# A change to a kernel

A Trainium2 kernel in raw Bass. Each change is traced through the code before it is run; then its result is given, and at the end why.

## The inputs

From the reference program:

~~~python
kernel_name = 'mk_xattn_seq_d2_seqx_r2_b4c051'
~~~

The reference program's inputs, by name, type and shape:

~~~text
x: float32 [4, 1024, 512]
ctx_1024: float32 [4, 64, 512]
L0_xattn_Wq_s: float32 [16, 512, 32]
L0_xattn_bq_s: float32 [16, 32]
L0_xattn_Wk_s: float32 [16, 512, 32]
L0_xattn_bk_s: float32 [16, 32]
L0_xattn_Wv_s: float32 [16, 512, 32]
L0_xattn_bv_s: float32 [16, 32]
L0_xattn_W1: float32 [512, 512]
L0_xattn_b1: float32 [512]
L0_xattn_g1: float32 [512]
L0_xattn_be1: float32 [512]
L0_xattn_Wq_c: float32 [16, 512, 32]
L0_xattn_bq_c: float32 [16, 32]
L0_xattn_Wk_c: float32 [16, 512, 32]
L0_xattn_bk_c: float32 [16, 32]
L0_xattn_Wv_c: float32 [16, 512, 32]
L0_xattn_bv_c: float32 [16, 32]
L0_xattn_W2: float32 [512, 512]
L0_xattn_b2: float32 [512]
L0_xattn_g2: float32 [512]
L0_xattn_be2: float32 [512]
L0_xattn_g3: float32 [512]
L0_xattn_be3: float32 [512]
L0_xattn_Wf1: float32 [512, 2048]
L0_xattn_bf1: float32 [2048]
L0_xattn_Wf2: float32 [2048, 512]
L0_xattn_bf2: float32 [512]
L1_xattn_Wt: float32 [512, 512]
L1_xattn_bt: float32 [512]
L1_xattn_Wv: float32 [512, 512]
L1_xattn_bv: float32 [512]
L1_xattn_Wg: float32 [512, 1024]
L1_xattn_bg: float32 [512]
L1_xattn_gamma: float32 [512]
L1_xattn_beta: float32 [512]
~~~

## The kernel

This version passes the check below. Parts that the changes do not touch are left out, as marked.

~~~python
import numpy as np
import concourse.bass as bass
from concourse import mybir
from contextlib import ExitStack
F32 = mybir.dt.float32
F32R = mybir.dt.float32r
BF16 = mybir.dt.bfloat16
ALU = mybir.AluOpType
ACT = mybir.ActivationFunctionType
AX = mybir.AxisListType.X
NB, T, C, H, DH = 4, 1024, 512, 16, 32
S = 64
KT = 4
EPS = 1e-5
SCALE = 1.0 / (DH ** -0.5)
NEG = -1e30
COLS = (("g1", 4), ("be1", 4), ("g2", 4), ("be2", 4), ("g3", 4), ("be3", 4), ("bq_s", 4), ("bk_s", 4), ("bv_s", 4),
        ("bq_c", 4), ("bk_c", 4), ("bf1", 16), ("bt", 4), ("bv1", 4))
class Signal:
    def __init__(self, sem, base=0):
        self.sem, self.base = sem, base
    def again(self, n):
        return Signal(self.sem, self.base + n)
# ... lines 24 to 26 left out
    def wait_ge(self, signal, n):
        n += signal.base
        if self.passed.get(id(signal.sem), 0) < n:
            self.passed[id(signal.sem)] = n
            self.e.wait_ge(signal.sem, n)
class Space:
    pass
# ... lines 34 to 60 left out
    e.matmul(dst, lh, rh, start=start, stop=False)
    e.matmul(dst, lh, rl, start=False, stop=False)
    return e.matmul(dst, ll, rh, start=False, stop=stop)
# ... lines 64 to 79 left out
def ln_times(b, qt, ld, lnT):
    d = 0.7 * (lnT - ld)
    out = [(ld, ("ld", b, qt))] + [(ld + (0.4 + 0.1 * i) * d, ("st", b, qt, i)) for i in range(2)]
    out += [(ld + 0.6 * d, ("va", b, qt)), (ld + 0.9 * d, ("rs", b, qt))]
    out += [(ld + (1.1 + 0.1 * i) * d, ("nm", b, qt, i)) for i in range(2)]
    for kp in range(2):
        at = lnT + 0.05 * kp
        out += [(at, ("lnT", b, qt, kp)), (at + 0.01, ("lnh", b, qt, kp)), (at + 0.03, ("lnl", b, qt, kp))]
    return out
def proj_times(g, c2, wq, start, end):
    out = [(start + (end - start) * k / 4, ("pj", g, c2, wq, k)) for k in range(KT)]
    return out + [(end, ("pjh", g, c2, wq)), (end + 0.03, ("pjl", g, c2, wq))]
# ... lines 92 to 101 left out
def attn_steps(g, c2):
# ... lines 103 to 108 left out
                yield ("pv", g, c2, j - 1), 800 * (512 - max(0, 128 * (j - 1 - 4 * c2))) / 512
# ... lines 110 to 132 stand in the diff
            at = (g - 1.8, g - 1.6, g - 1.4, g - 1.2)
# ... lines 134 to 141 stand in the diff
            end = g + (1 if c2 else cut)
# ... lines 143 to 214 left out
def program(nc, A, out):
    top = ExitStack()
    with top:
        sems = {}
        def sem(name):
            if name not in sems:
                sems[name] = Signal(top.enter_context(nc.semaphore(name)))
            return sems[name]
        def sb(ctx, name, shape, dt=F32):
            return ctx.enter_context(nc.sbuf_tensor(name, shape, dt))
        psum = top.enter_context(nc.psum_tensor("psum", [128, 8, 512], F32))
        bank = [psum[:, i, :] for i in range(8)]
        dram = lambda name, shape: nc.dram_tensor(name, shape, F32, kind="Internal").ap()
# ... lines 228 to 230 left out
        wh_d, wl_d = dram("wh_d", [C, C]), dram("wl_d", [C, C])
        vp_d, wvp_d, u_d = dram("vp_d", [NB, C]), dram("wvp_d", [NB, C]), dram("u_d", [NB, C])
        rs_d = dram("rs_d", [32, 4, 512])
        gb_d, cb_d = dram("gb_d", [1, C]), dram("cb_d", [NB, 1])
        x_d = A["x"].rearrange("b t c -> (b t) c")
        out_d = out.rearrange("b t c -> (b t) c")
        ident = sb(top, "ident", [128, 128])
        identb = sb(top, "identb", [128, 128], BF16)
        mask_ts = sb(top, "mask_ts", [128, 512], BF16)
        mask_st = sb(top, "mask_st", [128, 128], BF16)
        cols = sb(top, "cols", [128, 68])
        small = sb(top, "small", [128, 2, 128])
# ... lines 243 to 246 left out
        half = sb(top, "half", [128, 8])
        col_at, n = {}, 0
        for name, width in COLS:
            col_at[name] = n
            n += width
        def col(name, k, rows=slice(0, 128)):
            return cols[rows, col_at[name] + k:col_at[name] + k + 1]
        s_half, s_const, s_identb, d_cols, s_fence = sem("s_half"), sem("s_const"), sem("s_identb"), sem("d_cols"), sem("s_fence")
# ... lines 255 to 257 left out
        def stats_dve(e, w, xs, sm, s_ds, at, s_sq, sq_at, ready):
# ... lines 259 to 276 left out
            w.wait_ge(s_ds, at + 2 * nt + 4)
            e.tensor_scalar(u, u, -0.5, 1.5, ALU.mult, ALU.add).then_inc(s_ds.sem, 1)
            w.wait_ge(s_ds, at + 2 * nt + 5)
            e.tensor_tensor(r, r, u, ALU.mult).then_inc(s_ds.sem, 1)
        def stats_act(e, w, nt, sm, s_ds, at, s_sq):
            w.wait_ge(s_ds, at + 2 * nt + 1)
# ... lines 283 to 411 stand in the diff
        for s in O1:
            if s[0] == "lnT" or (s[0] == "vm" and s[3] == 0):
                Q.useA[s if s[0] == "lnT" else s[:3]] = len(Q.useA)
            if s[0] == "pj" and s[4] == 0:
                Q.useP[s[:4]] = len(Q.useP)
            if s[0] in ("mx", "mxT"):
# ... lines 418 to 422 left out
            if s[0] == "pv":
# ... lines 424 to 429 stand in the diff
        d_sa = sem("d_sa")
        d_cmp, d_rw, d_rs = sem("d_cmp"), sem("d_rw"), sem("d_rs")
        s_ones, s_set1, s_oh, s_wh1, s_wl1 = (sem(n) for n in ("s_ones", "s_set1", "s_oh", "s_wh1", "s_wl1"))
        s_bmm, s_bw = sem("s_bmm"), sem("s_bw")
        s_ds1, s_rs1, s_nrm, s_xh1, s_xl1 = (sem(n) for n in ("s_ds1", "s_rs1", "s_nrm", "s_xh1", "s_xl1"))
# ... lines 435 to 442 left out
        def bankA(u):
            return bank[BA[u % len(BA)]]
# ... lines 445 to 460 left out
        def freeM(w, u):
            if u >= len(BM):
                kind = Q.kindM[u - len(BM)]
                if kind[0] == "mx":
# ... lines 465 to 482 stand in the diff
                        w.wait_ge(s_bmm, 1)
# ... lines 484 to 499 stand in the diff
                                    Q.stage[2 * wq + part][:, ts].bitcast(F32)).then_inc(stk(par, wq, c2).sem, 16)
                elif s[0] == "f0":
                    f = s[1]
                    w.wait_ge(s_freeS, Q.useS["fin", f] + 1)
                    e.dma_start(cmp[f % 2], Q.esum[f % 2][0][0:128:32, :]).then_inc(d_cmp.sem, 16)
# ... lines 505 to 508 left out
                elif s[0] == "f2":
# ... lines 510 to 515 stand in the diff
                    (b, gg), c2 = divmod(f // 2, 4), f % 2
                    w.wait_ge(s_rec, f + 1)
# ... lines 518 to 524 stand in the diff
                            pattern=[[-1, 4], [0, 128]], channel_multiplier=1).then_inc(s_set1.sem, 1)
            w.wait_ge(s_set1, 2)
            for s in O1:
                if s[0] == "rs":
                    _, b, qt = s
                    n, sm = 4 * b + qt, small[:, qt % 2, :]
# ... lines 531 to 534 left out
                elif s[0] == "pv" and s[3]:
                    _, g, c2, j = s
                    off = max(0, 128 * (j - 4 * c2))
                    for i in range(4):
                        at = Q.slot[g, c2, j, i]
# ... lines 540 to 545 left out
                        e.tensor_tensor(es, es, er, ALU.add).then_inc(s_add.sem, 1)
# ... lines 547 to 560 stand in the diff
                    _, b, qt, kp = s
                    u = Q.useA[s]
                    freeA(w, u)
# ... lines 564 to 570 stand in the diff
                    b, gg = divmod(g, 4)
                    u = Q.useP["pj", g, c2, wq]
                    if k == 0:
                        freeP(w, u)
                    w.wait_ge(s_wl1, 4 * wq + 4)
# ... lines 576 to 581 left out
                elif s[0] == "mx":
                    _, g, r = s
                    ti, h0, per, c0, wd, diag = MAXU[r]
                    par, u = g % 2, Q.useM[s]
# ... lines 586 to 605 left out
                elif s[0] == "vm":
                    _, b, st, k = s
# ... lines 608 to 617 left out
                elif s[0] == "sc":
                    _, g, c2, j, i = s
                    par, off, u = g % 2, max(0, 128 * (j - 4 * c2)), Q.useS[s]
                    ps = bankS(u)
                    freeS(w, u)
# ... lines 623 to 629 stand in the diff
                        t = e.matmul(ps[:, off:off + 128], identb[:], mask_st[:], start=False, stop=True)
                    t.then_inc(s_fillS.sem, 1)
                elif s[0] == "pv":
                    _, g, c2, j = s
                    gg, nj, off = g % 4, 4 * c2 + 4, max(0, 128 * (j - 4 * c2))
                    for i in range(4):
# ... lines 636 to 641 stand in the diff
                                 start=j == 0, stop=j == nj - 1).then_inc(s_pv.sem, 1)
                elif s[0] == "fin":
# ... lines 644 to 648 left out
                    for i in range(4):
                        w.wait_ge(s_add, Q.slot[g, c2, 4 * c2 + 3, i] + 1)
# ... lines 651 to 659 stand in the diff
                        e.activation(Q.W["qkv"[j]][0][:, k, :], raw1(j)[:, k, :], ACT.Identity, bias=0.0,
                                     scale=col("g1", k)).then_inc(s_wh1.sem, 1)
                elif s[0] == "lnh":
                    _, b, qt, kp = s
                    u = Q.useA["lnT", b, qt, kp]
# ... lines 665 to 670 left out
                elif s[0] == "pjh":
                    _, g, c2, wq = s
# ... lines 673 to 675 left out
                    if g:
                        w.wait_ge(stk((g - 1) % 2, wq, c2), 48 * ((g - 1) // 2 + 1))
                    e.activation(Q.stage[2 * wq][:, 512 * c2:512 * c2 + 512], bankP(u), ACT.Identity,
                                 bias=col(("bq_s", "bk_s")[wq], g % 4), scale=1.0).then_inc(s_hi.sem, 1)
                elif s[0] == "tq":
                    _, g, c2, i = s
                    u = Q.useM["mxT", g, c2]
# ... lines 683 to 688 stand in the diff
                    _, b, st = s
                    u = Q.useA["vm", b, st]
                    w.wait_ge(s_fillA, u + 1)
                    if b:
                        w.wait_ge(s_pv, Q.pv[4 * b - 1, 1, st, 3] + 1)
                    e.activation(Q.v[:, st, :], bankA(u), ACT.Copy).then_inc(s_v.sem, 1)
                elif s[0] == "sc":
# ... lines 696 to 698 left out
                    if j:
                        at = Q.slot[g, c2, j, i]
                        dst = Q.er[:, at % 8, off:512]
                        if at >= 8:
                            w.wait_ge(s_add, at - 7)
                            w.wait_ge(s_pv, Q.pv[Q.slot_of[at - 8]] + 1)
                        else:
                            w.wait_ge(s_wl1, 12)
# ... lines 707 to 713 stand in the diff
                elif s[0] == "sao":
                    _, g, c2 = s
# ... lines 716 to 736 stand in the diff
                        w.wait_ge(s_wh1, 4 * j + k + 1)
                        e.scalar_tensor_tensor(Wl[:, k, :], raw1(j)[:, k, :], col("g1", k), Wh[:, k, :].bitcast(F32),
# ... lines 739 to 752 stand in the diff
                    _, b, qt = s
                    n, sm = 4 * b + qt, small[:, qt % 2, :]
                    w.wait_ge(s_ds1, 5 * n + 4)
                    e.tensor_scalar(sm[:, 96:98], sm[:, 64:68].rearrange("p (t a) -> p t a", a=2)[:, :, 1], EPS, None,
                                    ALU.add).then_inc(s_ds1.sem, 1)
# ... lines 758 to 764 stand in the diff
                    w.wait_ge(s_xh1, 8 * b + 2 * qt + kp + 1)
                    e.tensor_tensor(xl, bankA(u).rearrange("p (k t) -> p k t", k=2), xh.bitcast(F32),
                                    ALU.subtract).then_inc(s_xl1.sem, 1)
                elif s[0] == "pjl":
# ... lines 769 to 774 stand in the diff
                    _, g, r = s
                    ti, h0, per, c0, wd, diag = MAXU[r]
                    u, mx = Q.useM[s], Q.mx[:, g % 2, :]
# ... lines 778 to 780 left out
                    at = 4 * ti + h0 if diag else 32 + 4 * (ti - 4) + h0
# ... lines 782 to 789 left out
                elif s[0] == "mxm":
                    g = s[1]
                    mx = Q.mx[:, g % 2, :]
# ... lines 793 to 873 left out
            e.dma_start(R.ct[:], A["ctxT"].rearrange("(k p) n -> p k n", p=128)).then_inc(d_ct2.sem, 16)
# ... lines 875 to 1031 left out
                        e.activation(R.ah[:, k, :], R.sx[:, k, :], ACT.Identity, bias=col("bv_s", k), scale=1.0).then_inc(s_ah.sem, 1)
# ... lines 1033 to 1040 left out
                    e.activation(R.ys[k % 2][:], bank[u % 3], ACT.Identity, bias=col("be2", k), scale=col("g2", k)).then_inc(s_y2.sem, 1)
# ... lines 1042 to 1047 left out
                    e.activation(R.qh[c % 2][:, m, :], bank[u % 3], ACT.Identity, bias=col("bq_c", m), scale=1.0).then_inc(s_qh.sem, 1)
# ... lines 1049 to 1056 left out
                                     ACT.Identity, bias=col("bk_c", m, r), scale=1.0).then_inc(s_kh.sem, 1)
# ... lines 1058 to 1094 left out
                        e.scalar_tensor_tensor(R.al[:, k, :], R.sx[:, k, :], col("bv_s", k), R.ah[:, k, :].bitcast(F32),
                                               ALU.add, ALU.subtract).then_inc(s_al.sem, 1)
# ... lines 1097 to 1123 left out
                    e.scalar_tensor_tensor(R.ql[c % 2][:, m, :], bank[u % 3], col("bq_c", m), R.qh[c % 2][:, m, :].bitcast(F32),
                                           ALU.add, ALU.subtract).then_inc(s_ql.sem, 1)
# ... lines 1126 to 1132 left out
                        e.scalar_tensor_tensor(dl, bank[5 + u % 3][r, 0:256].rearrange("p (b s) -> p b s", s=S), col("bk_c", m, r),
                                               dh.bitcast(F32), ALU.add, ALU.subtract).then_inc(s_kl.sem, 1)
# ... lines 1135 to 1178 left out
        with ExitStack() as ctx:
# ... lines 1180 to 1188 left out
            F.bfb = sb(ctx, "bfb", [128, C])
# ... lines 1190 to 1197 stand in the diff
        s_ds3, s_sq3 = [s_ds1.again(80), sem("s_ds3")], [s_rcp.again(32), sem("s_sq3")]
        s_nm3, s_bx3 = [s_nrm.again(32), sem("s_nm3")], [s_add.again(len(Q.slot)), s_pv.again(len(Q.pv))]
        s_fill3, s_y3 = [s_fillA.again(64), s_fillM.again(720)], [s_xh1.again(32), s_red.again(688)]
        s_x3, s_r3 = [s_xl1.again(32), s_tq.again(128)], [s_hi.again(64), s_freeS.again(len(Q.useS))]
        s_h3, s_out3, s_o3 = [s_lo.again(64), s_rec.again(32)], [s_fillS.again(len(Q.useS)), sem("s_out3")], [
# ... lines 1203 to 1328 left out
                                 bias=col("be3", k), scale=col("g3", k)).then_inc(s_y3[p].sem, 1)
# ... lines 1330 to 1340 left out
                                     bias=col("bf1", m), scale=1.0).then_inc(s_r3[p].sem, 1)
# ... lines 1342 to 1428 left out
        G.use = {}
# ... lines 1430 to 1526 left out
        def dve4(e, w):
            for s in O4:
# ... lines 1529 to 1555 left out
                elif s[0] == "be":
# ... lines 1557 to 1559 left out
                    e.tensor_tensor(g[:], g[:], G.rows[:, 1, :], ALU.add).then_inc(s_be.sem, 1)
        block = top.enter_context(nc.Block())
        def run(e, phases):
# ... lines 1563 to 1585 stand in the diff
    from concourse import mybir as _mybir
    from concourse.bass_utils import run_bass_kernel_spmd as _run
    f = {k[9:] if k.startswith("L") else k: _np.asarray(a) for k, a in inputs.items() if not k.startswith("L1")}
    g = {k[9:]: _np.asarray(a) for k, a in inputs.items() if k.startswith("L1")}
    heads = lambda w: w.transpose(1, 0, 2).reshape(512, 512)
    column = lambda v: v.reshape(-1, 128).T
    lay = {"x": f["x"], "ctxT": f["ctx_1024"].reshape(256, 512).T}
    stacked = lambda w: w.reshape(-1, 4, 4, 32).transpose(0, 1, 3, 2).reshape(-1, 512)
    for s in "sc":
        for n in "qkv":
            lay[f"W{n}_{s}"] = heads(f[f"W{n}_{s}"])
            lay[f"b{n}_{s}"] = f[f"b{n}_{s}"].reshape(512)
# ... lines 1598 to 1610 stand in the diff
    nc = _bacc.Bacc("TRN2", target_bir_lowering=False, num_devices=1, dynamic_dma_scratch_size=1024)
    arrays, aps = {}, {}
    for n, a in lay.items():
        a = _np.ascontiguousarray(a)
# ... lines 1615 to 1620 left out
~~~

## The check

Each version is built for the chip and then run in the instruction-level simulator with its race detector on. The run must end, and the outputs must be finite and agree with the reference within bounds. A version can fail by a data race, a semaphore race, a deadlock, NaN or inf, wrong values, a read of memory that it has not written, or a refusal by the build. The simulator fills memory that was never written with NaN and refuses most reads of bytes that still belong to an earlier tile.

## Change 1, to the kernel above

~~~diff
--- before.py
+++ after.py
@@ -110,23 +110,38 @@
     yield ("none",), 200
 def order1():
     cut = 0.29
-    t = [(-2.5, ("wld", 0)), (-2.4, ("wld", 1)), (-2.05, ("wld", 2)), (-2.15, ("wh", 0)), (-1.95, ("wh", 1)), (-1.6, ("wh", 2))]
+    at0 = lambda us: us / 58 - 1.42
+    t = [(at0(a), s) for a, s in ((1.1, ("zld", 0)), (1.3, ("wld", 0)), (1.4, ("wld", 1)), (1.7, ("zld", 1)), (30, ("wld", 2)),
+                                  (21, ("wh", 0)), (26, ("wh", 1)), (48, ("wh", 2)), (34, ("zp",)), (78, ("oh1",)))]
+    for qt in range(4):
+        t += [(at0(a), s) for a, s in zip((1 + 0.25 * qt, *([(4, 4.2, 5, 6, 7, 7.1), (11, 11.2, 12, 13, 14, 14.1), (18, 18.2, 19, 20, 22, 22.2),
+                                                            (23, 23.2, 24, 25, 28, 28.2)][qt])),
+                                          (("ld", 0, qt), ("st", 0, qt, 0), ("st", 0, qt, 1), ("va", 0, qt), ("rs", 0, qt),
+                                           ("nm", 0, qt, 0), ("nm", 0, qt, 1)))]
+        for kp in range(2):
+            at = (8, 16, 31, 35)[qt] + 2.5 * kp
+            t += [(at0(at), ("lnT", 0, qt, kp)), (at0(at + 1), ("lnh", 0, qt, kp)), (at0(at + 2), ("lnl", 0, qt, kp))]
+    for u in range(13):
+        at = (14, 17, 20, 26)[u] if u < 4 else 40 + 0.8 * (u - 4) if u < 8 else 44 + 3 * (u - 8)
+        t += [(at0(at), ("z", u)), (at0(at + (5 if u == 2 else 2.5)), ("ze", u))]
+        if u < 4 or u in (8, 12):
+            t.append((at0(at + (6 if u == 2 else 4)), ("zo", u)))
     for b in range(NB):
         for qt in range(4):
-            if b == 0:
-                t += ln_times(0, qt, -2.55 if qt == 0 else -2.04 + 0.18 * qt, -1.95 + 0.18 * qt)
-            else:
+            if b:
                 t += ln_times(b, qt, 4 * b - 2.4 if qt == 0 else 4 * b - 2.16 + 0.225 * qt, 4 * b - 1.98 + 0.225 * qt)
         for st in range(8):
             if b == 0:
-                s, d = -1.32 + 0.07 * st + (0.15 if st > 3 else 0), 0.05
+                s, d = at0(54 + 3.2 * st), 0.05
             else:
                 s, d = 4 * b - 1 + cut + (1 - cut) * (st + 2.2) / 9, 0.057
             t += spread(s, s + d, [(("vm", b, st, k), 1) for k in range(KT)])
             t.append((s + d, ("ve", b, st)))
     for g in range(16):
         if g == 0:
-            at = (-1.66, -1.59, -1.1, -1.03)
+            at = [at0(a) for a in (26, 32, 41, 47)]
+        elif g == 1:
+            at = (-0.22, -0.13, -0.02, 0.08)
         elif g % 4 == 0:
             at = (g - 1.67, g - 1.5, g - 1.22, g - 1.11)
         else:
@@ -134,8 +149,8 @@
         for c2 in range(2):
             for wq in range(2):
                 n = 2 * c2 + wq
-                t += proj_times(g, c2, wq, at[n], at[n] + (0.05 if g == 0 else 0.07 if g % 4 == 0 else 0.15))
-                t.append((at[n] + 0.1 if g == 0 else g - 1 + 0.01 + 0.12 * n, ("stack", g, c2, wq)))
+                t += proj_times(g, c2, wq, at[n], at[n] + (0.05 if g < 2 else 0.07 if g % 4 == 0 else 0.15))
+                t.append((at[n] + 0.1 if g == 0 else max(at[n] + 0.2, g - 1 + 0.01 + 0.12 * n), ("stack", g, c2, wq)))
         t += spread(g - 0.75, g - 0.4, max_steps(g, 0)) + spread(g - 0.4, g + cut - 0.06, max_steps(g, 1))
         for c2 in range(2):
             t += spread(g + cut * c2, g + (1 if c2 else cut), attn_steps(g, c2))
@@ -283,129 +298,38 @@
             e.activation(sm[:, 112:112 + nt], sm[:, 96:96 + nt], ACT.Sqrt).then_inc(s_sq.sem, 1)
         def norm_dve(e, x, o, sm, i):
             return e.tensor_scalar(o, x, sm[:, 64 + 2 * i:65 + 2 * i], sm[:, 104 + i:105 + i], ALU.subtract, ALU.mult)
-        P = Space()
-        with ExitStack() as ctx:
-            P.wt = sb(ctx, "wt", [128, KT, C])
-            P.wg = sb(ctx, "wg", [128, 8, C])
-            P.wv = sb(ctx, "wv1", [128, KT, C])
-            P.wh = sb(ctx, "wh", [128, KT, C], F32R)
-            P.wl = sb(ctx, "wl", [128, KT, C], F32R)
-            P.ct = sb(ctx, "ct4", [128, KT, NB, S])
-            P.pl = sb(ctx, "pl", [128, KT, NB])
-            P.vcol = sb(ctx, "vcol", [128, KT, NB])
-            P.rows = sb(ctx, "rows", [NB, 2, C])
-            P.orow = [sb(ctx, f"orow{i}", [NB, C]) for i in range(4)]
-            P.ocb = sb(ctx, "ocb", [NB, 1])
-        bt = cols[:, col_at["bt"]:col_at["bt"] + 4]
-        d_rows, d_ct0, d_wv0, d_wt0, d_wg0, d_out0 = (sem(n) for n in ("d_rows", "d_ct0", "d_wv0", "d_wt0", "d_wg0", "d_out0"))
-        s_mm0, s_dve0, s_act0 = sem("s_mm0"), sem("s_dve0"), sem("s_act0")
-        def sp0(e, w):
-            for name, width in COLS:
-                e.dma_start(cols[:, col_at[name]:col_at[name] + width], A[name]).then_inc(d_cols.sem, 16)
-            for j, nm in enumerate(("bv1r", "bg")):
-                e.dma_start(P.rows[0:NB, j, :], A[nm].partition_broadcast(NB)).then_inc(d_rows.sem, 16)
-            e.dma_start(P.ct[:], A["ctxT"].rearrange("(k p) (b s) -> p k b s", p=128, s=S)).then_inc(d_ct0.sem, 16)
-            e.dma_start(P.wv[:], A["Wv1"].rearrange("(k p) n -> p k n", p=128)).then_inc(d_wv0.sem, 16)
-            e.dma_start(P.wt[:], A["Wt"].rearrange("(k p) n -> p k n", p=128)).then_inc(d_wt0.sem, 16)
-            e.dma_start(P.wg[:], A["Wg"].rearrange("(k p) n -> p k n", p=128)).then_inc(d_wg0.sem, 16)
-            w.wait_ge(s_dve0, 7)
-            e.dma_start(vp_d, P.orow[0][:]).then_inc(d_out0.sem, 16)
-            w.wait_ge(s_act0, 1)
-            e.dma_start(wvp_d, P.orow[1][:]).then_inc(d_out0.sem, 16)
-            w.wait_ge(s_act0, 2)
-            e.dma_start(u_d, P.orow[2][:]).then_inc(d_out0.sem, 16)
-            w.wait_ge(s_act0, 3)
-            e.dma_start(cb_d, P.ocb[:]).then_inc(d_out0.sem, 16)
-            w.wait_ge(s_dve0, 8)
-            e.dma_start(gb_d, P.orow[3][0:1, :]).then_inc(d_out0.sem, 16)
-            for m in range(4):
-                w.wait_ge(s_act0, 4 + m)
-                e.dma_start(wh_d[128 * m:128 * m + 128, :], P.wh[:, m, :].bitcast(F32)).then_inc(d_out0.sem, 16)
-                w.wait_ge(s_dve0, 9 + m)
-                e.dma_start(wl_d[128 * m:128 * m + 128, :], P.wl[:, m, :].bitcast(F32)).then_inc(d_out0.sem, 16)
-            w.wait_ge(d_out0, 16 * 13)
-            w.wait_ge(d_cols, 16 * len(COLS))
-        def pool0(e, w):
-            e.memset(half[:], -0.5).then_inc(s_half.sem, 1)
-            w.wait_ge(s_half, 1)
-            e.memset(ident[:], 0.0).then_inc(s_const.sem, 1)
-            w.wait_ge(s_const, 1)
-            e.affine_select(out=ident[:], in_=ident[:], compare_op=ALU.not_equal, fill=1.0, base=0,
-                            pattern=[[-1, 128]], channel_multiplier=1).then_inc(s_const.sem, 1)
-            e.memset(mask_ts[:], 0.0).then_inc(s_const.sem, 1)
-            e.memset(mask_st[:], 0.0).then_inc(s_const.sem, 1)
-            w.wait_ge(s_const, 3)
-            e.affine_select(out=mask_ts[:, 384:512], in_=mask_ts[:, 384:512], compare_op=ALU.is_ge, fill=NEG, base=0,
-                            pattern=[[-1, 128]], channel_multiplier=1).then_inc(s_const.sem, 1)
-            w.wait_ge(s_const, 4)
-            e.affine_select(out=mask_st[:], in_=mask_st[:], compare_op=ALU.is_ge, fill=NEG, base=0,
-                            pattern=[[1, 128]], channel_multiplier=-1).then_inc(s_const.sem, 1)
-        def pe0(e, w):
-            def native(u, m, n, lhs, rhs):
-                for k in range(KT):
-                    t = e.matmul(bank[u % 8][0:m, 0:n], lhs(k), rhs(k), start=k == 0, stop=k == 3)
-                t.then_inc(s_mm0.sem, 1)
-            w.wait_ge(d_wv0, 16)
-            w.wait_ge(s_dve0, 2)
-            for m in range(4):
-                native(m, 128, NB, lambda k: P.wv[:, k, 128 * m:128 * m + 128], lambda k: P.pl[:, k, :])
-            native(4, NB, C, lambda k: P.pl[:, k, :], lambda k: P.wv[:, k, :])
-            w.wait_ge(s_dve0, 6)
-            w.wait_ge(d_wt0, 16)
-            native(5, NB, C, lambda k: P.vcol[:, k, :], lambda k: P.wt[:, k, :])
-            w.wait_ge(d_wg0, 16)
-            native(6, NB, C, lambda k: P.vcol[:, k, :], lambda k: P.wg[:, 4 + k, :])
-            w.wait_ge(d_cols, 16 * len(COLS))
-            native(7, NB, 1, lambda k: P.vcol[:, k, :], lambda k: bt[:, k:k + 1])
-            native(8, 1, C, lambda k: bt[:, k:k + 1], lambda k: P.wg[:, k, :])
-            w.wait_ge(s_dve0, 7)
-            for m in range(4):
-                native(9 + m, 128, C, lambda k: P.wt[:, k, 128 * m:128 * m + 128], lambda k: P.wg[:, k, :])
-        def dve0(e, w):
-            w.wait_ge(s_const, 2)
-            e.tensor_copy(identb[:], ident[:]).then_inc(s_identb.sem, 1)
-            w.wait_ge(d_ct0, 16)
-            e.tensor_reduce(P.pl[:], P.ct[:], AX, ALU.add).then_inc(s_dve0.sem, 1)
-            w.wait_ge(s_dve0, 1)
-            e.tensor_scalar(P.pl[:], P.pl[:], 1.0 / S, None, ALU.mult).then_inc(s_dve0.sem, 1)
-            w.wait_ge(d_cols, 16 * len(COLS))
-            for m in range(4):
-                w.wait_ge(s_mm0, m + 1)
-                e.tensor_scalar(P.vcol[:, m, :], bank[m][:, 0:NB], col("bv1", m), None, ALU.add).then_inc(s_dve0.sem, 1)
-            w.wait_ge(d_rows, 32)
-            w.wait_ge(s_mm0, 5)
-            e.tensor_tensor(P.orow[0][:], bank[4][0:NB, :], P.rows[:, 0, :], ALU.add).then_inc(s_dve0.sem, 1)
-            w.wait_ge(s_mm0, 9)
-            e.tensor_tensor(P.orow[3][0:1, :], bank[0][0:1, :], P.rows[0:1, 1, :], ALU.add).then_inc(s_dve0.sem, 1)
-            for m in range(4):
-                w.wait_ge(s_act0, 4 + m)
-                e.tensor_tensor(P.wl[:, m, :], bank[1 + m], P.wh[:, m, :].bitcast(F32), ALU.subtract).then_inc(s_dve0.sem, 1)
-        def act0(e, w):
-            for u, dst, src in ((5, P.orow[1][:], bank[5][0:NB, :]), (6, P.orow[2][:], bank[6][0:NB, :]),
-                                (7, P.ocb[:], bank[7][0:NB, 0:1])):
-                w.wait_ge(s_mm0, u + 1)
-                e.activation(dst, src, ACT.Copy).then_inc(s_act0.sem, 1)
-            for m in range(4):
-                w.wait_ge(s_mm0, 10 + m)
-                e.activation(P.wh[:, m, :], bank[1 + m], ACT.Copy).then_inc(s_act0.sem, 1)
-        Q = Space()
+        Q, Z = Space(), Space()
         with ExitStack() as ctx:
             Q.W = {nm: (sb(ctx, f"w{nm}h", [128, KT, C], F32R), sb(ctx, f"w{nm}l", [128, KT, C], F32R)) for nm in "qkv"}
             Q.er = sb(ctx, "er", [128, 8, 512])
-            Q.xr = sb(ctx, "xr", [128, 2, 512])
             Q.xh = sb(ctx, "xh", [128, KT, T], F32R)
             Q.xl = sb(ctx, "xl", [128, KT, T], F32R)
             Q.v = sb(ctx, "v", [128, 8, C])
             Q.stage = [sb(ctx, f"stage{i}", [128, T], F32R) for i in range(4)]
-            Q.qs = [sb(ctx, f"qs{p}", [128, 4, T], F32R) for p in range(2)]
-            Q.ks = [sb(ctx, f"ks{p}", [128, 4, T], F32R) for p in range(2)]
+            Q.mx = sb(ctx, "mx", [128, 2, 48])
+            Q.qs = [sb(ctx, "qs0", [128, 4, T], F32R)]
+            Q.ks = [sb(ctx, "ks0", [128, 4, T], F32R)]
+            Z.pl = sb(ctx, "pl", [128, KT, NB])
+            Z.vcol = sb(ctx, "vcol", [128, KT, NB])
+            Z.ocb = sb(ctx, "ocb", [NB, 1])
+            with ExitStack() as early:
+                Z.wt = sb(early, "wt", [128, KT, C])
+                Z.wg = sb(early, "wg", [128, 8, C])
+                Z.wv = sb(early, "wv1", [128, KT, C])
+                Z.ct = sb(early, "ct4", [128, KT, NB, S])
+                Z.wh = sb(early, "wh", [128, 2, C], F32R)
+                Z.wl = sb(early, "wl", [128, 2, C], F32R)
+                Z.orow = [sb(early, f"orow{i}", [NB, C]) for i in range(4)]
+            Q.qs.append(sb(ctx, "qs1", [128, 4, T], F32R))
+            Q.ks.append(sb(ctx, "ks1", [128, 4, T], F32R))
+            Q.xr = sb(ctx, "xr", [128, 2, 512])
             Q.esum = [[sb(ctx, f"es{o}{i}", [128, 512]) for i in range(4)] for o in range(2)]
             Q.sao = [sb(ctx, f"sao{o}", [128, 512]) for o in range(2)]
             Q.rs = sb(ctx, "rs", [128, 512])
-            Q.mx = sb(ctx, "mx", [128, 2, 48])
         ones = sm4[:].rearrange("p b e -> p (b e)")
         cmp = [small[:, o, 24:40] for o in range(2)]
-        oh = Q.esum[0][0][96:100, 0:512].rearrange("p (i n) -> p i n", i=4)
+        oh = Q.stage[3][96:100, 0:512].bitcast(F32).rearrange("p (i n) -> p i n", i=4)
+        bt = cols[:, col_at["bt"]:col_at["bt"] + 4]
         BA, BP, BM, BS, BO = (0,), (1,), (2, 3), (4, 5, 6), 7
         O1 = order1()
         Q.useA, Q.useP, Q.useM, Q.useS, Q.slot, Q.pv = {}, {}, {}, {}, {}, {}
@@ -424,6 +348,10 @@
                 for i in range(4):
                     Q.pv[s[1:] + (i,)] = len(Q.pv)
         Q.kindA, Q.kindM, Q.slot_of = list(Q.useA), list(Q.useM), {at: k for k, at in Q.slot.items()}
+        d_rows, d_ct0, d_wv0, d_wt0, d_wg0, d_out0 = (sem(n) for n in ("d_rows", "d_ct0", "d_wv0", "d_wt0", "d_wg0", "d_out0"))
+        d_wg1, d_x0 = sem("d_bf"), [sem(f"d_fr{j}") for j in range(4)]
+        d_zm, d_oh1 = [sem("d_zm0"), sem("d_zm1")], sem("d_oh1")
+        s_mm0, s_dve0, s_act0 = sem("s_mm0"), sem("s_dve0"), sem("s_act0")
         d_raw1 = [sem("d_raw10"), sem("d_raw11")]
         d_x = [sem(f"d_x{i}") for i in range(2)]
         d_stk = {(par, w, c2): sem(f"d_stk{par}{w}{c2}") for par in range(2) for w in range(2) for c2 in range(2)}
@@ -465,18 +393,56 @@
                     w.wait_ge(s_red, len(MAXU) * kind[1] + kind[2] + 1)
                 else:
                     w.wait_ge(s_tq, 8 * kind[1] + 4 * kind[2] + 4)
+            elif u == 0:
+                w.wait_ge(s_bw, 2)
         def freeS(w, u):
             if u >= len(BS):
                 w.wait_ge(s_freeS, u - len(BS) + 1)
             else:
-                w.wait_ge(s_bw, 3)
+                w.wait_ge(s_dve0, 12)
+                w.wait_ge(s_act0, 7)
         def xn_ready(w, b, qt, k):
             w.wait_ge(s_xl1, 8 * b + 2 * qt + k // 2 + 1)
+        def early_done(w):
+            w.wait_ge(s_mm0, 13)
+            w.wait_ge(d_out0, 16 * 5)
+            for j in range(2):
+                w.wait_ge(d_zm[j], 64)
+        def x_rows(b, qt, i):
+            return Q.xr[:, i, :] if b else Q.v[:, 2 * qt + i, :]
         def raw1(j):
             return Q.er[:, 4 * (j % 2):4 * (j % 2) + 4, :]
         def sp1(e, w):
+            e.dma_start(cols[:], A["cols"]).then_inc(d_cols.sem, 16)
             for s in O1:
-                if s[0] == "wld":
+                if s == ("zld", 0):
+                    e.dma_start(Z.wt[:], A["Wt"].rearrange("(k p) n -> p k n", p=128)).then_inc(d_wt0.sem, 16)
+                    e.dma_start(Z.wg[:, 0:4, :], A["Wg"][0:C, :].rearrange("(k p) n -> p k n", p=128)).then_inc(d_wg0.sem, 16)
+                elif s == ("zld", 1):
+                    e.dma_start(Z.ct[:], A["ctxT"].rearrange("(k p) (b s) -> p k b s", p=128, s=S)).then_inc(d_ct0.sem, 16)
+                    e.dma_start(Z.wv[:], A["Wv1"].rearrange("(k p) n -> p k n", p=128)).then_inc(d_wv0.sem, 16)
+                    e.dma_start(Z.orow[0][:], A["bv1r"].partition_broadcast(NB)).then_inc(d_rows.sem, 16)
+                    e.dma_start(Z.orow[3][0:1, :], A["bg"].partition_broadcast(1)).then_inc(d_rows.sem, 16)
+                    e.dma_start(Z.wg[:, 4:8, :], A["Wg"][C:2 * C, :].rearrange("(k p) n -> p k n", p=128)).then_inc(d_wg1.sem, 16)
+                elif s == ("zo", 8):
+                    w.wait_ge(s_dve0, 11)
+                    e.dma_start(vp_d, Z.orow[0][:]).then_inc(d_out0.sem, 16)
+                elif s == ("zo", 12):
+                    for u, (dst, src) in enumerate(((wvp_d, Z.orow[1]), (u_d, Z.orow[2]), (cb_d, Z.ocb))):
+                        w.wait_ge(s_act0, u + 5)
+                        e.dma_start(dst, src[:]).then_inc(d_out0.sem, 16)
+                    w.wait_ge(s_dve0, 12)
+                    e.dma_start(gb_d, Z.orow[3][0:1, :]).then_inc(d_out0.sem, 16)
+                elif s[0] == "zo":
+                    m = s[1]
+                    w.wait_ge(s_dve0, m + 1)
+                    for dst, src in ((wh_d, Z.wh), (wl_d, Z.wl)):
+                        e.dma_start(dst[128 * m:128 * m + 128, :], src[:, m % 2, :].bitcast(F32)).then_inc(d_zm[m % 2].sem, 16)
+                elif s[0] == "oh1":
+                    early_done(w)
+                    w.wait_ge(s_oh, 8)
+                    e.dma_start(Q.ks[1][96:100, :, :].bitcast(F32), Q.ks[0][96:100, :, :].bitcast(F32)).then_inc(d_oh1.sem, 16)
+                elif s[0] == "wld":
                     j = s[1]
                     if j == 2:
                         w.wait_ge(s_wl1, 4)
@@ -484,16 +450,23 @@
                     e.dma_start(raw1(j), A[f"W{'qkv'[j]}_s"].rearrange("(k p) n -> p k n", p=128)).then_inc(d_raw1[j % 2].sem, 16)
                 elif s[0] == "ld":
                     _, b, qt = s
-                    if b or qt:
+                    r0 = b * T + qt * 256
+                    if b == 0:
+                        e.dma_start(Q.v[:, 2 * qt:2 * qt + 2, :],
+                                    x_d[r0:r0 + 256, :].rearrange("(i p) n -> p i n", p=128)).then_inc(d_x0[qt].sem, 16)
+                        continue
+                    early_done(w)
+                    if b > 1 or qt:
                         w.wait_ge(s_fillA, Q.useA[("lnT", b, qt - 1, 1) if qt else ("lnT", b - 1, 3, 1)] + 1)
                     for i in range(2):
-                        r0 = b * T + qt * 256 + i * 128
-                        e.dma_start(Q.xr[:, i, :], x_d[r0:r0 + 128, :]).then_inc(d_x[i].sem, 16)
+                        e.dma_start(Q.xr[:, i, :], x_d[r0 + 128 * i:r0 + 128 * i + 128, :]).then_inc(d_x[i].sem, 16)
                 elif s[0] == "stack":
                     _, g, c2, wq = s
                     par, ts = g % 2, slice(512 * c2, 512 * c2 + 512)
                     if g >= 2:
                         w.wait_ge(s_fillS, lastS(g - 2))
+                    elif g:
+                        early_done(w)
                     w.wait_ge(s_lo, 4 * g + 2 * c2 + wq + 1)
                     for r, part in enumerate(((0, 1, 0), (0, 0, 1))[wq]):
                         e.dma_start((Q.qs, Q.ks)[wq][par][32 * r:32 * r + 32, :, ts].bitcast(F32),
@@ -510,6 +483,7 @@
                     f = s[1]
                     w.wait_ge(d_rw, 16 * (f + 1))
                     w.wait_ge(d_sa, 16 * f)
+                    early_done(w)
                     e.dma_start(Q.rs[:], rs_d[f].unsqueeze(1).broadcast_to((4, 32, 512))).then_inc(d_rs.sem, 16)
                 elif s[0] == "f3":
                     f = s[1]
@@ -518,7 +492,23 @@
                     e.dma_start(sa_d[128 * gg:128 * gg + 128, b * T + c2 * 512:b * T + c2 * 512 + 512],
                                 Q.rs[:]).then_inc(d_sa.sem, 16)
             w.wait_ge(d_sa, 16 * 32)
+            w.wait_ge(d_oh1, 16)
         def pool1(e, w):
+            e.memset(half[:], -0.5).then_inc(s_half.sem, 1)
+            w.wait_ge(s_half, 1)
+            e.memset(ident[:], 0.0).then_inc(s_const.sem, 1)
+            w.wait_ge(s_const, 1)
+            e.affine_select(out=ident[:], in_=ident[:], compare_op=ALU.not_equal, fill=1.0, base=0,
+                            pattern=[[-1, 128]], channel_multiplier=1).then_inc(s_const.sem, 1)
+            e.memset(mask_ts[:], 0.0).then_inc(s_const.sem, 1)
+            e.memset(mask_st[:], 0.0).then_inc(s_const.sem, 1)
+            w.wait_ge(s_const, 3)
+            e.affine_select(out=mask_ts[:, 384:512], in_=mask_ts[:, 384:512], compare_op=ALU.is_ge, fill=NEG, base=0,
+                            pattern=[[-1, 128]], channel_multiplier=1).then_inc(s_const.sem, 1)
+            w.wait_ge(s_const, 4)
+            e.affine_select(out=mask_st[:], in_=mask_st[:], compare_op=ALU.is_ge, fill=NEG, base=0,
+                            pattern=[[1, 128]], channel_multiplier=-1).then_inc(s_const.sem, 1)
+            w.wait_ge(s_const, 6)
             e.memset(oh, 0.0).then_inc(s_set1.sem, 1)
             w.wait_ge(s_set1, 1)
             e.affine_select(out=oh, in_=oh, compare_op=ALU.not_equal, fill=-1.0, base=0,
@@ -547,14 +537,45 @@
         def pe1(e, w):
             w.wait_ge(s_const, 6)
             w.wait_ge(s_identb, 1)
+            native = {}
+            for m in range(4):
+                native[m] = 128, C, lambda k, m=m: Z.wt[:, k, 128 * m:128 * m + 128], lambda k: Z.wg[:, k, :]
+                native[4 + m] = 128, NB, lambda k, m=m: Z.wv[:, k, 128 * m:128 * m + 128], lambda k: Z.pl[:, k, :]
+            native[8] = NB, C, lambda k: Z.pl[:, k, :], lambda k: Z.wv[:, k, :]
+            native[9] = NB, C, lambda k: Z.vcol[:, k, :], lambda k: Z.wt[:, k, :]
+            native[10] = NB, C, lambda k: Z.vcol[:, k, :], lambda k: Z.wg[:, 4 + k, :]
+            native[11] = NB, 1, lambda k: Z.vcol[:, k, :], lambda k: bt[:, k:k + 1]
+            native[12] = 1, C, lambda k: bt[:, k:k + 1], lambda k: Z.wg[:, k, :]
             for s in O1:
-                if s[0] == "wh":
+                if s[0] == "z":
+                    u = s[1]
+                    m, n, lhs, rhs = native[u]
+                    if u < 4:
+                        w.wait_ge(d_wt0, 16)
+                        w.wait_ge(d_wg0, 16)
+                        if u == 3:
+                            w.wait_ge(s_dve0, 1)
+                    elif u < 9:
+                        w.wait_ge(d_wv0, 16)
+                        w.wait_ge(s_dve0, 8 if u == 8 else 6)
+                    else:
+                        w.wait_ge(s_dve0, 10 if u < 11 else 11)
+                        if u == 12:
+                            w.wait_ge(s_act0, 5)
+                        w.wait_ge(d_wg1, 16)
+                        w.wait_ge(d_cols, 16)
+                    for k in range(KT):
+                        t = e.matmul(bank[4 + u % 3][0:m, 0:n], lhs(k), rhs(k), start=k == 0, stop=k == 3)
+                    t.then_inc(s_mm0.sem, 1)
+                elif s[0] == "wh":
                     j = s[1]
                     w.wait_ge(d_raw1[j % 2], 16 * (j // 2 + 1))
-                    w.wait_ge(d_cols, 16 * len(COLS))
+                    w.wait_ge(d_cols, 16)
+                    if j == 2:
+                        w.wait_ge(s_bw, 1)
                     for m in range(4):
                         for k in range(KT):
-                            t = e.matmul(bank[7 - j][:, m:m + 1], raw1(j)[:, k, 128 * m:128 * m + 128], col("be1", k),
+                            t = e.matmul(bank[(BO, BM[0], BO)[j]][:, m:m + 1], raw1(j)[:, k, 128 * m:128 * m + 128], col("be1", k),
                                          start=k == 0, stop=k == 3)
                     t.then_inc(s_bmm.sem, 1)
                 elif s[0] == "lnT":
@@ -564,7 +585,7 @@
                     w.wait_ge(s_nrm, 8 * b + 2 * qt + 2)
                     for n in range(4):
                         k, i = 2 * kp + n // 2, n % 2
-                        t = e.transpose(bankA(u)[:, 128 * n:128 * n + 128], Q.xr[:, i, 128 * k:128 * k + 128], ident[:])
+                        t = e.transpose(bankA(u)[:, 128 * n:128 * n + 128], x_rows(b, qt, i)[:, 128 * k:128 * k + 128], ident[:])
                     t.then_inc(s_fillA.sem, 1)
                 elif s[0] == "pj":
                     _, g, c2, wq, k = s
@@ -623,7 +644,9 @@
                     w.wait_ge(stk(par, 0, c2), 48 * (g // 2 + 1))
                     w.wait_ge(stk(par, 1, j // 4), 48 * (g // 2 + 1))
                     w.wait_ge(s_tq, 8 * g + 4 * c2 + i + 1)
-                    w.wait_ge(s_oh, 16)
+                    w.wait_ge(s_oh, 8)
+                    if par:
+                        w.wait_ge(d_oh1, 16)
                     t = e.matmul(ps[:, off:512], Q.ks[par][0:100, i, 128 * j:128 * j + 128],
                                  Q.qs[par][0:100, i, 512 * c2 + off:512 * c2 + 512], start=True, stop=j < 4 * c2)
                     if j >= 4 * c2:
@@ -636,6 +659,9 @@
                         w.wait_ge(s_freeS, Q.useS["sc", g, c2, j, i] + 1)
                         w.wait_ge(s_v, 8 * (g // 4) + j + 1)
                         w.wait_ge(s_sao, 2 * g + c2)
+                        w.wait_ge(s_bw, 3)
+                        w.wait_ge(s_dve0, 12)
+                        w.wait_ge(s_act0, 7)
                         src = Q.er[:, Q.slot[g, c2, j, i] % 8, :] if j else Q.esum[c2][i][:]
                         h = 128 * gg + 32 * i
                         e.matmul(bank[BO][32 * i:32 * i + 32, off:512], Q.v[:, j, h:h + 32], src[:, off:512],
@@ -651,9 +677,20 @@
                         t = e.matmul(bankS(u)[32 * i:32 * i + 32, :], ones, Q.esum[c2][i][:], start=True, stop=True)
                     t.then_inc(s_fillS.sem, 1)
         def act1(e, w):
-            w.wait_ge(d_cols, 16 * len(COLS))
+            w.wait_ge(d_cols, 16)
             for s in O1:
-                if s[0] == "wh":
+                if s[0] == "ze" and 9 <= s[1] <= 11:
+                    u = s[1]
+                    w.wait_ge(s_mm0, u + 1)
+                    dst, n = ((Z.orow[1], C), (Z.orow[2], C), (Z.ocb, 1))[u - 9]
+                    e.activation(dst[:], bank[4 + u % 3][0:NB, 0:n], ACT.Copy).then_inc(s_act0.sem, 1)
+                elif s[0] == "ze" and s[1] < 4:
+                    u = m = s[1]
+                    w.wait_ge(s_mm0, u + 1)
+                    if m >= 2:
+                        w.wait_ge(d_zm[m % 2], 32)
+                    e.activation(Z.wh[:, m % 2, :], bank[4 + u % 3], ACT.Copy).then_inc(s_act0.sem, 1)
+                elif s[0] == "wh":
                     j = s[1]
                     w.wait_ge(d_raw1[j % 2], 16 * (j // 2 + 1))
                     for k in range(KT):
@@ -683,6 +720,8 @@
                     w.wait_ge(s_fillM, u + 1)
                     if g >= 2:
                         w.wait_ge(s_fillS, lastS(g - 2))
+                    elif g:
+                        early_done(w)
                     e.activation(Q.qs[g % 2][96:100, i, 512 * c2:512 * c2 + 512], bankM(u)[96:100, :],
                                  ACT.Copy).then_inc(s_tq.sem, 1)
                 elif s[0] == "ve":
@@ -707,7 +746,7 @@
                             w.wait_ge(s_bmm, 3)
                     else:
                         dst = Q.esum[c2][i][:]
-                        w.wait_ge(s_oh, 16)
+                        early_done(w)
                         if n >= 2:
                             w.wait_ge(d_cmp, 16 * (n - 1))
                     e.activation(dst, bankS(u)[:, off:512], ACT.Exp, scale=SCALE).then_inc(s_freeS.sem, 1)
@@ -716,21 +755,45 @@
                     w.wait_ge(s_pv, Q.pv[g, c2, 4 * c2 + 3, 3] + 1)
                     if g:
                         w.wait_ge(s_rec, 2 * g + c2 - 1)
+                    early_done(w)
                     e.activation(Q.sao[c2][:], bank[BO], ACT.Copy).then_inc(s_sao.sem, 1)
                 elif s[0] == "fin":
                     u = Q.useS[s]
                     w.wait_ge(s_fillS, u + 1)
                     e.activation(Q.esum[s[1] % 2][0][:], bankS(u), ACT.Copy).then_inc(s_freeS.sem, 1)
         def dve1(e, w):
+            w.wait_ge(s_const, 2)
+            e.tensor_copy(identb[:], ident[:]).then_inc(s_identb.sem, 1)
             e.memset(ones, 1.0).then_inc(s_ones.sem, 1)
             w.wait_ge(s_set1, 2)
-            for p in range(2):
-                for q in range(8):
-                    e.tensor_copy(Q.ks[p][96:100, :, 128 * q:128 * q + 128], oh).then_inc(s_oh.sem, 1)
-            w.wait_ge(d_cols, 16 * len(COLS))
+            for q in range(8):
+                e.tensor_copy(Q.ks[0][96:100, :, 128 * q:128 * q + 128], oh).then_inc(s_oh.sem, 1)
+            w.wait_ge(d_cols, 16)
             w.wait_ge(s_const, 5)
             for s in O1:
-                if s[0] == "wh":
+                if s[0] == "zp":
+                    w.wait_ge(d_ct0, 16)
+                    e.tensor_reduce(Z.pl[:], Z.ct[:], AX, ALU.add).then_inc(s_dve0.sem, 1)
+                    w.wait_ge(s_dve0, 5)
+                    e.tensor_scalar(Z.pl[:], Z.pl[:], 1.0 / S, None, ALU.mult).then_inc(s_dve0.sem, 1)
+                elif s[0] == "ze" and 4 <= s[1] < 8:
+                    m = s[1] - 4
+                    w.wait_ge(s_mm0, m + 5)
+                    e.tensor_scalar(Z.vcol[:, m, :], bank[4 + (m + 4) % 3][:, 0:NB], col("bv1", m), None, ALU.add).then_inc(s_dve0.sem, 1)
+                elif s in (("ze", 8), ("ze", 12)):
+                    u = s[1]
+                    n, row = (NB, Z.orow[0][:]) if u == 8 else (1, Z.orow[3][0:1, :])
+                    w.wait_ge(d_rows, 32)
+                    w.wait_ge(s_mm0, u + 1)
+                    e.tensor_tensor(row, bank[4 + u % 3][0:n, :], row, ALU.add).then_inc(s_dve0.sem, 1)
+                elif s[0] == "ze" and s[1] < 4:
+                    u = m = s[1]
+                    w.wait_ge(s_act0, 1 + m)
+                    if m >= 2:
+                        w.wait_ge(d_zm[m % 2], 32)
+                    e.tensor_tensor(Z.wl[:, m % 2, :], bank[4 + u % 3], Z.wh[:, m % 2, :].bitcast(F32),
+                                    ALU.subtract).then_inc(s_dve0.sem, 1)
+                elif s[0] == "wh":
                     j = s[1]
                     Wh, Wl = Q.W["qkv"[j]]
                     for k in range(KT):
@@ -739,14 +802,17 @@
                                                ALU.mult, ALU.subtract).then_inc(s_wl1.sem, 1)
                     w.wait_ge(s_bmm, j + 1)
                     at = col_at[("bq_s", "bk_s", "bv_s")[j]]
-                    e.tensor_tensor(cols[:, at:at + 4], bank[7 - j][:, 0:4], cols[:, at:at + 4], ALU.add).then_inc(s_bw.sem, 1)
+                    e.tensor_tensor(cols[:, at:at + 4], bank[(BO, BM[0], BO)[j]][:, 0:4], cols[:, at:at + 4], ALU.add).then_inc(s_bw.sem, 1)
                 elif s[0] == "st":
                     _, b, qt, i = s
                     n, sm = 4 * b + qt, small[:, qt % 2, :]
-                    w.wait_ge(d_x[i], 16 * (n + 1))
+                    if b:
+                        w.wait_ge(d_x[i], 16 * (n - 3))
+                    else:
+                        w.wait_ge(d_x0[qt], 16)
                     if n >= 2:
                         w.wait_ge(s_rs1, n - 1)
-                    e.bn_stats(sm[:, 6 * i:6 * i + 6], Q.xr[:, i, :]).then_inc(s_ds1.sem, 1)
+                    e.bn_stats(sm[:, 6 * i:6 * i + 6], x_rows(b, qt, i)).then_inc(s_ds1.sem, 1)
                     w.wait_ge(s_ds1, 5 * n + 2 * i + 1)
                     e.bn_aggr(sm[:, 64 + 2 * i:66 + 2 * i], sm[:, 6 * i:6 * i + 6]).then_inc(s_ds1.sem, 1)
                 elif s[0] == "va":
@@ -758,7 +824,7 @@
                 elif s[0] == "nm":
                     _, b, qt, i = s
                     w.wait_ge(s_rs1, 4 * b + qt + 1)
-                    norm_dve(e, Q.xr[:, i, :], Q.xr[:, i, :], small[:, qt % 2, :], i).then_inc(s_nrm.sem, 1)
+                    norm_dve(e, x_rows(b, qt, i), x_rows(b, qt, i), small[:, qt % 2, :], i).then_inc(s_nrm.sem, 1)
                 elif s[0] == "lnl":
                     _, b, qt, kp = s
                     u, xh, xl = Q.useA["lnT", b, qt, kp], *(q[:, 2 * kp:2 * kp + 2, 256 * qt:256 * qt + 256] for q in (Q.xh, Q.xl))
@@ -769,6 +835,7 @@
                     _, g, c2, wq = s
                     u, ts = Q.useP["pj", g, c2, wq], slice(512 * c2, 512 * c2 + 512)
                     w.wait_ge(s_hi, 4 * g + 2 * c2 + wq + 1)
+                    w.wait_ge(s_oh, 8)
                     e.scalar_tensor_tensor(Q.stage[2 * wq + 1][:, ts], bankP(u), col(("bq_s", "bk_s")[wq], g % 4),
                                            Q.stage[2 * wq][:, ts].bitcast(F32), ALU.add, ALU.subtract).then_inc(s_lo.sem, 1)
                 elif s[0] == "mx":
@@ -1190,8 +1257,8 @@
             F.raw = [sb(ctx, f"fw{i}", [128, 1024]) for i in range(4)]
             F.wvb = [sb(ctx, f"wvb{i}", [128, C]) for i in range(2)]
         O3 = order3()
-        d_bf, d_cb, d_wvb = sem("d_bf"), sem("d_cb"), [sem(f"d_wvb{b}") for b in range(NB)]
-        d_fr = [sem(f"d_fr{j}") for j in range(4)]
+        d_bf, d_cb, d_wvb = d_wg1.again(16), sem("d_cb"), [sem(f"d_wvb{b}") for b in range(NB)]
+        d_fr = [d_x0[j].again(16) for j in range(4)]
         d_fx = [[sem(f"d_fx{p}{i}") for i in range(2)] for p in range(2)]
         d_fs = [[sem(f"d_fs{p}{i}") for i in range(2)] for p in range(2)]
         s_wh3, s_wl3, s_ag, s_rt, s_rtp, s_rta, s_rw = (sem(n) for n in ("s_wh3", "s_wl3", "s_ag", "s_rt", "s_rtp", "s_rta", "s_rw"))
@@ -1563,23 +1630,23 @@
             w = Waits(e)
             for k, phase in enumerate(phases):
                 phase(e, w)
-                if k < 4:
+                if k < 3:
                     fence(e, w, k)
         @block.tensor
         def _(e):
-            run(e, (pe0, pe1, pe2, pe3, pe4))
+            run(e, (pe1, pe2, pe3, pe4))
         @block.scalar
         def _(e):
-            run(e, (act0, act1, act2, act3, act4))
+            run(e, (act1, act2, act3, act4))
         @block.vector
         def _(e):
-            run(e, (dve0, dve1, dve2, dve3, dve4))
+            run(e, (dve1, dve2, dve3, dve4))
         @block.gpsimd
         def _(e):
-            run(e, (pool0, pool1, pool2, pool3, pool4))
+            run(e, (pool1, pool2, pool3, pool4))
         @block.sync
         def _(e):
-            run(e, (sp0, sp1, sp2, sp3, sp4))
+            run(e, (sp1, sp2, sp3, sp4))
 def kernel(**inputs):
     import numpy as _np
     import concourse.bacc as _bacc
@@ -1598,13 +1665,13 @@
     for n in "qk":
         lay[f"W{n}_s"] = stacked(lay[f"W{n}_s"])
         lay[f"b{n}_s"] = stacked(lay[f"b{n}_s"])
-    for n in ("bq_s", "bk_s", "bv_s", "bq_c", "bk_c"):
-        lay[n] = column(lay[n])
-    for n in ("g1", "be1", "g2", "be2", "g3", "be3", "bf1"):
-        lay[n] = column(f[n])
+    vec = {n: lay.pop(n) for n in ("bq_s", "bk_s", "bv_s", "bq_c", "bk_c")}
+    vec.update({n: f[n] for n in ("g1", "be1", "g2", "be2", "g3", "be3", "bf1")})
+    vec.update({"bt": g["bt"], "bv1": g["bv"]})
+    lay["cols"] = _np.concatenate([column(vec[n]) for n, _ in COLS], axis=1)
     for n in ("W1", "W2", "Wf1", "Wf2", "b1", "b2", "bf2"):
         lay[n] = f[n]
-    lay["bt"], lay["bv1"], lay["bv1r"] = column(g["bt"]), column(g["bv"]), g["bv"]
+    lay["bv1r"] = g["bv"]
     lay["Wt"], lay["Wv1"], lay["Wg"] = g["Wt"], g["Wv"].T, g["Wg"].T
     for n in ("bg", "gamma", "beta"):
         lay[n] = g[n]
~~~

### Trace

1. The diff in order.
 - `order1`: new times for `zld`, `z`, `ze`, `zo`, `zp`, `oh1`; group 0 and 1 projections move.
 - Allocation: phase 0's `P` goes; `Z.wt`, `wg`, `wv`, `ct`, `wh`, `wl`, `orow` sit in an inner stack whose bytes `qs1`, `ks1`, `xr`, `esum` take over. `oh` moves to `Q.stage[3]`.
 - Semaphores: `d_wg1`, `d_x0`, `d_zm`, `d_oh1` arrive; `d_bf` and `d_fr` become bases on them.
 - `freeM`, `freeS`, `early_done`, `x_rows`: new waits; x of batch 0 lives in `Q.v`.
 - `sp1`, `pool1`, `pe1`, `act1`, `dve1`: phase 0 work interleaved; `z` uses banks 4 to 6, bias sums banks 7, 2, 7.
 - Phase list: one fence fewer. Host: a single `cols` array.

2. Is the early space handed over safely? `early_done` waits `s_mm0` 13, `d_out0` 80, and `d_zm[0]`, `d_zm[1]` at 64. The DMAs on `d_out0` are vp, wvp, u, cb, gb: five times 16. Each `zo` m below 4 issues two DMAs on `d_zm[m % 2]`, so two values of m give 64 each. All reads of `wt`, `wg`, `wv` are matmuls, within 13. `Z.ct` is read by the reduce, which precedes u=4. `orow`, `wh`, `wl` are last read by those DMAs. New tenants: `stack` g=1, `tq` g=1, `oh1`, `ld` with b>0 and the `j == 0` exp all call it, and so do `f2` and `sao`. This closes.

3. Does reuse of the two slots of `Z.wh` hold? For m=2, `act1` has `w.wait_ge(d_zm[m % 2], 32)`, which is both DMAs of m=0; the second of these followed the subtract that read `Z.wh`. m=2's own DMAs are issued only after that, so 32 has one meaning. Closed.

4. Does `oh` in `stage[3]` get overwritten early? `pjl` carries `w.wait_ge(s_oh, 8)`, and after the `affine_select` that builds `oh`, the eight copies into `ks[0]` are the only direct readers. The `ks[1]` rows come by DMA from `ks[0]`, and `sc` with `par` waits `d_oh1` 16. Closed.

5. Does `ve` overwrite x in `Q.v` too soon? It waits `s_fillA` for the `vm` fill, which sits on TensorE's queue after every `lnT` of batch 0 (last at 37.5, first `vm` at 54). The Trainium skill states matmuls start and complete in program order, so the transposes have read x. Closed.

6. Sequence of `s_dve0`. `z` times: u=0 to 3 at 14, 17, 20, 26; u=4 to 7 at 40, 40.8, 41.6, 42.4; u=8 to 12 at 44, 47, 50, 53, 56. `ze` comes 2.5 later, 5 for u=2. On VectorE: `ze` 0 to 3 give values 1 to 4 (16.5, 19.5, 25, 28.5); `zp` at 34 gives 5 and 6, matching its `w.wait_ge(s_dve0, 5)`; `ze` 4 to 7 at 42.5 to 44.9 give 7 to 10; `ze` 8 gives 11; `ze` 12 gives 12. `s_act0`: 1 to 4 from u=0 to 3, then 5, 6, 7 from u=9, 10, 11. The waits on 11, 12 and `u + 5` agree.

7. Bank reuse. The bank is `4 + u % 3`, so each u must follow the evacuation of u-3.
 - u=3, bank 4: needs `ze` 0, value 1; it waits 1.
 - u=4, bank 5: needs `ze` 1, value 2; it waits 6.
 - u=5, bank 6: needs 3; 6 suffices.
 - u=6, bank 4: needs `ze` 3, value 4; 6 suffices.
 - u=7, bank 4 + 1 = 5: needs `ze` 4, value 7. The line is `w.wait_ge(s_dve0, 8 if u == 8 else 6)`, so it waits 6. Short by one.
 - u=8, bank 6: needs `ze` 5, value 8; it waits 8.
 - u=9, bank 4: needs 9; it waits 10. u=10, bank 5: needs 10; it waits 10. u=11, bank 6: needs 11; it waits 11. u=12, bank 4: needs `s_act0` 5; it waits that.

8. Can something else order u=7 behind `ze` 4? By the times, `z` 7 stands at 42.4 and `ze` 4 at 42.5, so on this list TensorE's item precedes the VectorE evacuation. TensorE's items between u=4 and u=7 include `pj` (0,1,0) from about 41 and early `mx` steps from about 38.9. Their VectorE producers are `wh` 0 and 1 (21 and 26), `lnl` (last 39.5), `pjl` of the earlier projection, and the `mx` reductions of earlier units; all stand ahead of `ze` 4 in VectorE's order. ACT offers nothing: the value it would need comes after `ze` 4. The body of `freeP` and the tail of `order1` are left out; the printed times give no later VectorE item for them to wait on.

9. What the two instructions touch. u=4 leaves its product in `bank[5][0:128, 0:4]`; VectorE reads `bank[4 + (m + 4) % 3][:, 0:NB]` with m=0, the same four columns. u=7 has m=128, n=NB, so it writes exactly those words with `start=True`. TensorE's write and VectorE's read therefore touch the same bytes, with no wait between. The Trainium skill says a TensorE write and a VectorE read of one bank and quadrant at once raise `PSUM_COLLISION`, and that such accesses need a semaphore guard by bank. Should TensorE get ahead, `vcol` column 0 would hold block 3's product.

10. Remaining places. `wh` 1 uses bank 2, and `freeM` u=0 waits `s_bw` 2; `wh` 2 reuses bank 7 behind `s_bw` 1, and `pv` waits 3. `d_x[i]` at `16 * (n - 3)` gives 16 at n=4. `d_bf` and `d_fr` bases of 16 equal one earlier DMA each. The `cols` concatenation is 68 wide. None fails.

11. Weighing: only step 7 stays open. It does not depend on data, and the missing edge exists on every schedule, so the race detector should report TensorE's u=7 against VectorE's `ze` 4 on bank 5. Wrong values would be a consequence, met later than the race report. The forecast is a data race.

Verdict before the run: it fails with a data race (chance of passing: 4 in 100).

### Result

The version failed with a data race.

~~~text
PsumBankConflict: PSUM bank conflict (core 0): DVE READ(psum) and the earlier PE WRITE(psum) both use PSUM bank 5, partitions 0-31, and nothing orders them: the earlier instruction is PE instruction #132 and engine DVE is only synchronized with PE instructions through #130.
Prior Instruction I-212 :  PE Matmult out=[dt.float32@psum_set+2560:[[4096, 128], [1, 4]]] in=[dt.float32@pl_set+4:[[16, 128], [1, 4]], dt.float32@wv1_set+896:[[2048, 128], [1, 128]]] start_tensor_calc=False stop_tensor_calc=False tile_size=(128, 128) tile_position=(0, 0) 
Current Instruction I-19576 : DVE TensorScalarPtr wait:S[s_mm0]>=5 out=[dt.float32@vcol_set:[[16, 128], [1, 4]]] in=[dt.float32@psum_set+2560:[[4096, 128], [1, 4]], dt.float32@cols_set+64:[[68, 128], [1, 1]]] op0=AluOpType.add reverse0=False op1=AluOpType.bypass reverse1=False apply_transpose=False is_tensor_scalar_addr=False is_scalar_tensor_tensor=False is_tensor_tensor_scan=False negate_second_output=False  update:S[s_dve0]++1
~~~

## Trying a fix

Step 7 found this fault. PE I-212 is `z` 7, writing four columns of bank 5; DVE I-19576 is `ze` 4, reading them after `s_mm0` 5. The wait of `z` 7 on `s_dve0` 6 misses value 7; `z` 7 must also stand after `ze` 4 in `order1`, so the wait points backward.

~~~diff
--- before.py
+++ after.py
@@ -123,5 +123,5 @@
             t += [(at0(at), ("lnT", 0, qt, kp)), (at0(at + 1), ("lnh", 0, qt, kp)), (at0(at + 2), ("lnl", 0, qt, kp))]
     for u in range(13):
-        at = (14, 17, 20, 26)[u] if u < 4 else 40 + 0.8 * (u - 4) if u < 8 else 44 + 3 * (u - 8)
+        at = (14, 17, 20, 26)[u] if u < 4 else 40 + 0.9 * (u - 4) if u < 8 else 44 + 3 * (u - 8)
         t += [(at0(at), ("z", u)), (at0(at + (5 if u == 2 else 2.5)), ("ze", u))]
         if u < 4 or u in (8, 12):
@@ -558,5 +558,5 @@
                     elif u < 9:
                         w.wait_ge(d_wv0, 16)
-                        w.wait_ge(s_dve0, 8 if u == 8 else 6)
+                        w.wait_ge(s_dve0, max(6, u))
                     else:
                         w.wait_ge(s_dve0, 10 if u < 11 else 11)
~~~

`z` 7 now waits for 7, the increment of `ze` 4, and stands at 42.7 behind its 42.5, so no VectorE item ahead of `ze` 4 can need a TensorE item behind `z` 7. `ze` 5 to 7 move to 43.4, 44.3 and 45.2, still before `z` 8, `ze` 8 and `z` 9 as needed; every count stands. No new tile is added. The remaining risk is a second fault that the early stop hid, likely in left-out lines. Chance of passing: 83 in 100.

The patched version passed the check.

The run confirms that the two patched lines together pass; the patched version was not run on a chip. The wait on 7 cures the fault and gives up the overlap of `z` 7 with `ze` 4. "`z` 7 must also stand after `ze` 4" claims too much: the wait alone supplies the order. The factor 0.9 is a precaution against a deadlock through items that left-out lines place. The change otherwise stays whole.

## Why change 1 failed

The rule is the Trainium skill's, in its page on PSUM: a TensorE write and a VectorE read of one bank and quadrant need a semaphore between them. On a chip it measures `PSUM_COLLISION` and wrong read data, and an early u=7 would overwrite `vcol`'s source. In the passing kernel the `vcol` products were u=0 to 3 of `pe0`, and `bank[u % 8]` gave each its own bank.

The trace in hindsight. Step 7 decided it, with step 9 naming the same pair as the message, and step 6's count of `s_dve0` supplied the numbers. Step 8 rested partly on left-out lines (`freeP`, the tail of `order1`); the message settles that doubt, since it finds nothing ordering the pair. The pass of the patched version, which changes this wait and the times of `z` and `ze` 5 to 7, agrees with the closings of steps 2 to 5 and 10 in the simulator. No second fault showed, as step 11 expected.

To carry over. When a change makes matmuls rotate through fewer PSUM banks, compute for each one the semaphore value at which the bank's previous result is evacuated, and compare it with the value that matmul actually waits for. Where the value waited for is too low, look for another chain of waits that orders the pair, since such a chain serves as well.
